# A change to a kernel

A Trainium2 kernel in raw Bass. Each change is traced through the code before it is run; then its result is given, and at the end why.

## The inputs

The reference program's inputs, by name, type and shape:

~~~text
L0_attn_inputs: float32 [4, 2048, 256]
L0_attn_rotation_params: float32 [16, 16]
L0_attn_entangle_params: float32 [16, 16]
L0_ffn_W_r: float32 [256, 256]
L0_ffn_W_k: float32 [256, 256]
L0_ffn_W_v: float32 [256, 256]
L0_ffn_mu_r: float32 [256]
L0_ffn_mu_k: float32 [256]
L1_attn_wq: float32 [256, 256]
L1_attn_wk: float32 [256, 256]
L1_attn_wv: float32 [256, 256]
L1_attn_w1: float32 [1024, 256]
L1_attn_b1: float32 [1024]
L1_attn_w2: float32 [256, 1024]
L1_attn_b2: float32 [256]
L1_attn_g1: float32 [256]
L1_attn_be1: float32 [256]
L1_attn_g2: float32 [256]
L1_attn_be2: float32 [256]
L1_ffn_w_gate: int32 [768, 256]
L1_ffn_w_up: int32 [768, 256]
L1_ffn_w_down: int32 [256, 768]
~~~

## The kernel

This version passes the check below. Parts that the changes do not touch are left out, as marked.

~~~python
import concourse.bass as bass
from concourse import mybir
from concourse.alu_op_type import AluOpType as ALU
from contextlib import ExitStack
F32, FP16, I32 = mybir.dt.float32, mybir.dt.float16, mybir.dt.int32
ACT = mybir.ActivationFunctionType
AX = mybir.AxisListType
P = 128
B, T, C = 4, 2048, 256
EPS = 1e-5
H, D = 16, 16
NHD = B * H
BB = T // P
NB = B * BB
BANK = 512
QC = T // BANK
GH = P // D
GROUPS = NHD // GH
# ... lines 19 to 21 left out
ROUNDS = QC
ROUND_AT, GENERAL_AT = 8, 8
PARTS = 3
STRIP = 64
PARTS_MAX = 2
BIAS = 2 * D
LAST = 3 * D
COPIES = (0, STRIP)
OPERAND_SCALE, LOW_SCALE, MAX_SCALE = 2.0 ** 2, 2.0 ** 11, 2.0 ** 15
TINY = 1e-30
SAFE = 75.0
PROBS = 4
XBUFS = 2
QUARTERS = 4
NORM_AT = ROUNDS
UNITS = [[0], [1]] + [[g, g + 1] for g in range(2, GROUPS, 2)]
# ... lines 38 to 42 left out
CB = T // N
K4 = N // P
KC = C // P
F1, F2 = 1024, 768
M1, M2 = F1 // P, F2 // P
HG, DG = 4, 32
# ... lines 49 to 54 left out
FLOAT_WEIGHTS = (("wr", KC, C), ("wk", KC, C), ("wv", KC, C), ("aq", KC, C), ("akv", KC, 2 * C), ("w1", KC, F1), ("w2", M1, C),
                 ("mu_r", 1, KC), ("mu_k", 1, KC), ("b1", 1, M1))
INT_WEIGHTS = (("wg", KC, F2), ("wu", KC, F2), ("wd", M2, C))
ROWS = ("b2", "g1", "be1", "g2", "be2")
FLOAT_COLS = sum(k * n for _, k, n in FLOAT_WEIGHTS)
INT_COLS = sum(k * n for _, k, n in INT_WEIGHTS)
# ... lines 61 to 96 left out
class Chain:
    def __init__(self, eng, sem, base=0):
        self.eng, self.sem, self.base, self.n = eng, sem, base, 0
    def done(self, ins):
        ins.then_inc(self.sem, 1)
        self.n += 1
    def wait(self):
        self.eng.wait_ge(self.sem, self.base + self.n)
    def link(self, ins):
        self.done(ins)
        self.wait()
# ... lines 108 to 112 left out
def softmax_attention(nc, x_in, rot, ent, floats, ints, rows, weight_mem, row_mem, narrow, ident, heads_out, W, x2_dram, n2_dram, q_dram, kv_sums, layer_sem):
    with ExitStack() as ctx:
        sb = lambda n, s, d=F32: ctx.enter_context(nc.sbuf_tensor(n, s, d))
        sem = lambda n: ctx.enter_context(nc.semaphore(n))
        xs = sb("xs", [P, XBUFS * BB, C])
        result = sb("result", [P, 2, BB, D])
        identb = sb("identb", [P, P], FP16)
        neghalf = sb("neghalf", [P, BB])
        rot_row, ent_row = sb("rot_row", [P, C]), sb("ent_row", [P, C])
        width, root, inverse_root = sb("width", [P, KC]), sb("root", [P, KC]), sb("inverse_root", [P, KC])
        rot_col, ent_col = sb("rot_col", [P, KC]), sb("ent_col", [P, KC])
        q_factor, k_factor = sb("q_factor", [P, KC]), sb("k_factor", [P, KC])
        stats, mv, ve, rstd = sb("stats", [P, BB, 6]), sb("mv", [P, BB, 2]), sb("ve", [P, BB]), sb("rstd", [P, BB])
# ... lines 126 to 131 stand in the diff
        qk = sb("qk", [P, 2, BANK])
        parts = sb("parts", [P, 2 * PARTS, BANK], FP16)
        qT = [sb(f"qT{i}", [P, T], FP16) for i in range(2)]
        kT = [sb(f"kT{i}", [P, T], FP16) for i in range(2)]
        vals = [sb(f"vals{i}", [P, BB, 32]) for i in range(2)]
        sums = sb("sums", [P, BANK])
        recip = sb("recip", [P, QC, QC])
        chunk_max, neg_max = sb("chunk_max", [P, BB, QC]), sb("neg_max", [P, BB])
        max_split = sb("max_split", [P, BB, P], FP16)
# ... lines 141 to 153 left out
        split_dram = nc.dram_tensor("split_dram", [GROUPS, 2 * PARTS, P, T], FP16, kind="Internal").ap()
        ps = ctx.enter_context(nc.psum_tensor("ps", [P, 8, BANK], F32))
        SCORES = [ps[:, 2 * s:2 * s + 2, :].rearrange("p a n -> p (a n)") for s in range(SLOTS)]
        ACC = ps[:, 6, :]
# ... lines 158 to 168 stand in the diff
        scores_ready, exps_done, probs_free = sem("scores_ready"), sem("exps_done"), sem("probs_free")
        acc_free, sums_ready, result_full, recip_ready, result_read = (sem(n) for n in ("acc_free", "sums_ready", "result_full", "recip_ready", "result_read"))
        max_full, max_free, max_ready, max_step = sem("max_full"), sem("max_free"), sem("max_ready"), sem("max_step")
        heads_stored = [sem(f"heads_stored{i}") for i in range(2)]
        waited = sem("waited")
        fr_step, fr_full, fr_read = sem("fr_step"), sem("fr_full"), sem("fr_read")
        def norm_here(group, e):
            return (group // KC + 1) * QUARTERS + e - NORM_AT if group % KC == 0 and group // KC + 1 < B and NORM_AT <= e < NORM_AT + QUARTERS else None
        def bounds_here(group, e):
            for unit in UNITS[1:]:
                at = group - unit[0] + 1, e - ROUNDS
# ... lines 180 to 182 left out
        def parts_of(group, r):
            return probs[:, r, :].bitcast(FP16)[:, 0:2 * PARTS * BANK].rearrange("p (s n) -> p s n", s=2 * PARTS) if group == 0 else parts[:, :, :]
        MAX_USES = BB * QC + 2
# ... lines 186 to 211 stand in the diff
                    sp.wait_ge(scores_ready, (head - 1) * HALVES)
                src = split_dram[bass.ds(group, 1), :, e * D:(e + 1) * D, :].rearrange("g s p t -> (g s) p t")
                for at in COPIES:
                    sp.dma_start(qT[buf][at:at + 2 * D, :], src[0:2]).then_inc(qk_loaded[buf], 16)
# ... lines 216 to 221 stand in the diff
                for stored in heads_stored:
                    sp.wait_ge(stored, 16 * (c // CB + 1) * H // 2)
                if c > 0:
# ... lines 225 to 240 left out
                    sp.wait_ge(layer_sem("q_done"), c - 1)
                    sp.dma_start(q_dram[c - 2], flat(fr_q)).then_inc(layer_sem("q_stored"), 16)
            def store_result(head, buf):
# ... lines 244 to 257 stand in the diff
                    if e + 1 < GH:
                        load_operands(head + 1, group, e + 1)
                    elif not last:
# ... lines 261 to 266 stand in the diff
                        store_round(group + 1, e)
                    if e == 1 and group % KC == 0 and XBUFS <= group // KC + 1 < B:
                        load_x(group // KC + 1)
                    for step in steps_in(head, ROUND_AT, BB):
# ... lines 271 to 281 left out
        def _(pool):
            pool.memset(neghalf[:, :], -0.5).then_inc(pool_init, 1)
            for m in (ident, identb):
                pool.memset(m[:, :], 0.0).then_inc(pool_init, 1)
            pool.wait_ge(pool_init, 3)
            for m in (ident, identb):
                pool.affine_select(out=m[:, :], in_=m[:, :], compare_op=ALU.not_equal, fill=1.0, base=0,
                                   pattern=[[-1, P]], channel_multiplier=1).then_inc(consts, 1)
            def inverse_std(n):
                blocks = slice(n % QUARTERS * QC, (n % QUARTERS + 1) * QC)
                pool.wait_ge(var_ready, n + 1)
                pool.tensor_tensor(rstd[:, blocks], ve[:, blocks], neghalf[:, blocks], ALU.pow).then_inc(rstd_ready, 1)
# ... lines 294 to 301 stand in the diff
                    if at == here and 0 <= c - lag < EARLY:
                        pool.wait_ge(layer_sem("ve_" + l), c - lag + 1)
                        ve, rstd = (fr_ve_n2, fr_rstd_n2) if l == "n2" else (fr_ve[l], fr_rstd[l])
# ... lines 305 to 310 stand in the diff
                for step in steps_in(head, 0, GENERAL_AT):
                    front(step)
                if norm_here(group, e) is not None:
                    inverse_std(norm_here(group, e))
                if bounds_here(group, e) is not None and bounds_here(group, e)[1]:
                    widest_of(unit_of(bounds_here(group, e)[0] * GH))
                for step in steps_in(head, GENERAL_AT, BB):
# ... lines 318 to 321 left out
        def _(pe):
            pe.wait_ge(consts, 2)
            pe.sem_inc(probs_free, PROBS)
            pe.sem_inc(acc_free, 1)
            pe.sem_inc(max_free, 1)
            pe.sem_inc(result_read, 1)
            def turn_round(group, r):
                pe.wait_ge(round_staged, group * ROUNDS + r + 1)
                for k in range(QC):
                    last = nc.tensor.transpose(TURN[:, k * P:(k + 1) * P], staged[:, k, :], ident[:, :])
                last.then_inc(round_full, 1)
            def half_scores(i, slot, buf):
                j, half = i // 2, i % 2
                for n in range(2):
                    q0 = half * T // 2 + n * BANK
                    rows = slice(COPIES[n], COPIES[n] + STRIP)
                    last = nc.tensor.matmul(SCORES[slot][:, n * BANK:(n + 1) * BANK], kT[buf][rows, j * P:(j + 1) * P],
                                            qT[buf][rows, q0:q0 + BANK], start=True, stop=True)
# ... lines 340 to 346 stand in the diff
                    for c in range(QC):
                        pe.wait_ge(max_free, head * MAX_USES + k * QC + c + 1)
                        nc.tensor.matmul(TURN, qT[buf][:, bass.ds(k * P, P)], kT[buf][:, c * BANK:(c + 1) * BANK],
                                         start=True, stop=True).then_inc(max_full, 1)
                pe.wait_ge(max_ready, head + 1)
                for r in range(2):
                    pe.wait_ge(max_free, head * MAX_USES + BB * QC + r + 1)
                    for k in range(BB // 2):
                        last = nc.tensor.transpose(TURNB[:, k * P:(k + 1) * P], max_split[:, r * BB // 2 + k, :], identb[:, :])
                    last.then_inc(max_full, 1)
# ... lines 357 to 363 stand in the diff
                turn_round(0, r)
            pe.wait_ge(round_read, ROUNDS)
            def first_scores(general):
                if general:
                    general_scores(0, 0, 0)
                else:
                    pe.sem_inc(max_full, MAX_USES)
# ... lines 371 to 375 left out
            def tok_out(dst, x, blk, w, k):
                return nc.tensor.matmul(dst, x[:, k, blk * P:(blk + 1) * P], w[:, k, :], start=(k == 0), stop=(k == KC - 1))
            def front(step, part, head, rounds):
# ... lines 379 to 386 left out
                half = TURN.rearrange("p (b n) -> p b n", b=2)[:, part, :]
                if stage in ("turn_n0", "turn_n1", "turn_u0", "turn_u1"):
                    src, ready = (fr_a, layer_sem("n1_done")) if stage[5] == "n" else (fr_u, layer_sem("u_done"))
# ... lines 390 to 396 left out
                if stage in ("mix_r0", "mix_r1"):
                    if part == 0:
                        pe.wait_ge(weights_loaded, 48)
# ... lines 400 to 435 left out
            def key_block(head, j):
                group, e, buf, last = head // GH, head % GH, head % 2, head + 1 == NHD
# ... lines 438 to 456 left out
            def next_scores(head, j):
                group, e, buf, last = head // GH, head % GH, head % 2, head + 1 == NHD
# ... lines 459 to 472 left out
            def second_half(head, general):
                if head + 1 < NHD and not general:
                    pe.sem_inc(max_full, MAX_USES)
# ... lines 476 to 484 left out
                if pieces(head, BB):
                    pe.wait_ge(fr_read, pieces(head, BB))
# ... lines 487 to 501 left out
            for i, unit in enumerate(UNITS):
                pe.wait_ge(flags_ready, i + 1)
                pe.sem_inc(waited, 1)
# ... lines 505 to 511 left out
        def _(act):
            def front(step):
                c, at = step // PERIOD, step % PERIOD
                if at == 7 and 0 <= c < EARLY:
                    act.wait_ge(layer_sem("r_mm"), c + 1)
                    nc.scalar.activation(flat(fr_a), flat(fr_a), ACT.Tanh, scale=0.5).then_inc(layer_sem("r_read"), 1)
                if at == 5 and 0 <= c - 1 < EARLY:
                    act.wait_ge(layer_sem("k_low"), c)
                    nc.scalar.activation(flat(fr_k), flat(fr_k), ACT.Exp).then_inc(layer_sem("k_exp_done"), 1)
# ... lines 521 to 526 stand in the diff
                    if half == 0:
                        for step in steps_in(group * GH + at // HALVES, j, j + 1):
                            front(step)
                    j = at // 2
                    if half == 0:
                        act.wait_ge(probs_free, group * GH * BB + j + 1)
                    act.wait_ge(scores_ready, group * GH * HALVES + at + 1)
                    nc.scalar.activation(probs[:, j % PROBS, half * T // 2:(half + 1) * T // 2], SCORES[slot_of(at)], ACT.Exp,
                                         scale=OPERAND_SCALE ** -2).then_inc(exps_done, 1)
        @block.vector
# ... lines 537 to 590 stand in the diff
                    ins = V.tensor_scalar(qk[:, i, :], TURN, factor[:, group % KC:group % KC + 1], None, ALU.mult)
                ins.then_inc(round_read, 1)
                dve.wait_ge(round_read, group * ROUNDS + r + 1)
                high, low, high_down = out[:, 0:PARTS + 1:PARTS, :], out[:, 1:2 * PARTS:PARTS + 1, :], out[:, 2:PARTS + 2:2, :]
                ch.link(V.tensor_copy(high, qk[:, :, :]))
                V.tensor_scalar(high_down, high, 1 / LOW_SCALE, None, ALU.mult)
                ch.link(V.tensor_tensor(qk[:, :, :], qk[:, :, :], high, ALU.subtract))
                ch.link(V.tensor_scalar(low, qk[:, :, :], LOW_SCALE, None, ALU.mult))
                dve.sem_inc(parts_ready, 1)
            def bounds(group, last):
                unit = unit_of(group * GH)
                first = (group - UNITS[unit][0]) * GH
                ch = Chain(dve, bound_step, group * 6 + unit)
                for at in range(0, GH, GH // 2):
                    heads = slice(first + at, first + at + GH // 2)
# ... lines 606 to 609 left out
                if last:
                    V.tensor_reduce(widest[:, 0, :], bound[:, 0:first + GH, :].rearrange("p h k -> p (h k)"), AX.X, ALU.max).then_inc(bound_ready, 1)
                    dve.wait_ge(widest_ready, unit + 1)
                    ch.link(V.tensor_scalar(flags[:, unit:unit + 1], widest[:, 1, :], SAFE, None, ALU.is_gt))
                    dve.sem_inc(flags_ready, 1)
            def weights_of_group(group, at):
                first = group % KC * GH * D + at * D
                w = rot_row[:, first:first + GH // 2 * D]
                return w.rearrange("p (h d) -> p h d", h=GH // 2).unsqueeze(2).broadcast_to([P, GH // 2, BB, D])
            def prepare(head, group, e, general):
                buf = e % 2
# ... lines 621 to 626 left out
                else:
                    dve.sem_inc(bias_clear, 1)
                V.tensor_copy(vals[buf][:, :, 0:D], xs[:, bass.ds(group // KC % XBUFS * BB, BB), bass.ds(group % KC * P + e * D, D)]).then_inc(vals_ready, 1)
                if general:
                    with dve.Fori(0, BB) as k:
                        for c in range(QC):
                            dve.wait_ge(max_full, head * MAX_USES + k * QC + c + 1)
                            V.tensor_reduce(chunk_max[:, bass.ds(k, 1), c], TURN, AX.X, ALU.max).then_inc(max_free, 1)
                    dve.wait_ge(max_free, head * MAX_USES + BB * QC + 1)
# ... lines 636 to 640 left out
                    ch.wait()
                    for at in COPIES:
                        ch.done(V.scalar_tensor_tensor(cut(at, 1), neg_max[:, :], 1 / (len(COPIES) * MAX_SCALE), cut(at, 0), ALU.mult, ALU.subtract))
                    ch.wait()
                    dve.sem_inc(max_ready, 1)
                    dve.wait_ge(bias_clear, head + 1)
                    for r in range(2):
                        dve.wait_ge(max_full, head * MAX_USES + BB * QC + r + 1)
# ... lines 649 to 652 left out
                    dve.sem_inc(waited, 1)
                else:
                    dve.sem_inc(max_free, MAX_USES)
                    dve.sem_inc(max_ready, 1)
                    dve.sem_inc(max_step, MAX_STEPS)
                dve.wait_ge(bias_clear, head + 1)
                dve.wait_ge(vals_ready, head + 1)
                dve.sem_inc(operands_ready, 1)
            def finish(head, group, e):
                dve.wait_ge(probs_free, head * BB + BB + PROBS)
                V.tensor_copy(sums[:, :], ACC).then_inc(sums_ready, 1)
                dve.wait_ge(sums_ready, head + 1)
                dve.sem_inc(acc_free, 1)
                dve.wait_ge(result_full, head + 1)
                turned = TURN.rearrange("p (t c d) -> p t c d", t=QC, c=QC)
                V.reciprocal(recip[:, :, :], turned[:, :, :, D]).then_inc(recip_ready, 1)
                dve.wait_ge(recip_ready, head + 1)
                dst = result[:, e % 2, :, :].rearrange("p (c t) d -> p t c d", c=QC)
                if not (isinstance(head, int) and head < 2):
                    dve.wait_ge(heads_stored[e % 2], (group * (GH // 2) + e // 2) * 16)
                V.tensor_tensor(dst, turned[:, :, :, 0:D], recip[:, :, :].unsqueeze(3).broadcast_to([P, QC, QC, D]), ALU.mult).then_inc(result_read, 1)
# ... lines 674 to 687 left out
            def front_read(step):
                stage, c = piece_of(step)
                if stage is not None:
# ... lines 691 to 722 left out
                    fch.wait()
                    dve.sem_inc(fr_read, 1)
                    for last, name in (("mix_r1", layer_sem("r_mm")), ("mix_k1", layer_sem("k_act_done")), ("turn_u1", layer_sem("uT_done")), ("k1", layer_sem("k_low")), ("v1", layer_sem("v_read")), ("q1", layer_sem("q_low"))):
                        if stage == last:
                            dve.sem_inc(name, 1)
            def front_chain(step):
# ... lines 729 to 731 left out
                if at == 1 and 0 <= c < EARLY:
# ... lines 733 to 736 left out
                    fch.wait()
# ... lines 738 to 740 left out
                    fch.wait()
                    dve.sem_inc(layer_sem("mixed"), 1)
# ... lines 743 to 748 left out
                if at == 11 and 0 <= c < EARLY:
                    fch.link(front_apply("f", blk(fr_a), blk(fr_a), c))
                    fch.link(V.tensor_tensor(flat(fr_x), flat(fr_x), flat(fr_a), ALU.add))
                    dve.sem_inc(layer_sem("x2_done"), 1)
                    front_stats("x2", blk(fr_x), c)
                if at == 11 and 0 <= c - 1 < EARLY:
                    dve.wait_ge(layer_sem("k_exp_done"), c)
                    fch.link(V.tensor_tensor(flat(fr_k), flat(fr_k), flat(fr_q), ALU.add))
                    dve.sem_inc(layer_sem("k_feat_done"), 1)
                if at == 12 and 0 <= c < EARLY:
                    fch.link(front_apply("x2", blk(fr_a), blk(fr_x), c))
                    dve.sem_inc(layer_sem("n2_done"), 1)
# ... lines 761 to 763 left out
                if at == 13 and 0 <= c < EARLY:
# ... lines 765 to 769 left out
                    dve.sem_inc(layer_sem("u_done"), 1)
                if at == 17 and 0 <= c - 1 < EARLY:
                    dve.wait_ge(layer_sem("q_exp_done"), c)
                    fch.link(V.tensor_tensor(flat(fr_q), flat(fr_q), flat(fr_k), ALU.add))
                    dve.sem_inc(layer_sem("q_done"), 1)
# ... lines 775 to 783 left out
                    fch.link(V.tensor_tensor(fr_x[:, :, :].rearrange("p k (h d) -> p k h d", h=H), fr_x[:, :, :].rearrange("p k (h d) -> p k h d", h=H),
                                             fr_attn.rearrange("p h k d -> p k h d"), ALU.add))
                    front_stats("x1", blk(fr_x), n)
# ... lines 787 to 796 stand in the diff
                last_group = group + 1 == GROUPS
                turning = e < ROUNDS and not last_group
                if turning:
                    stage_round(group + 1, e)
# ... lines 801 to 803 left out
                if turning:
                    read_round(group + 1, e)
                if head == FRONT_FIRST - 1:
                    dve.wait_ge(weights_loaded, 48)
                    for i, mu in enumerate(("mu_r", "mu_k")):
                        fch.done(V.tensor_scalar(one_minus_mu[:, i, :], W[mu][:, 0, :], -1.0, 1.0, ALU.mult, ALU.add))
                    fch.done(V.memset(fr_n1T[:, :, 0:1], 0.0))
                    fch.done(V.memset(fr_v[:, :, :, P:P + 1], 1.0))
# ... lines 812 to 818 stand in the diff
                    V.tensor_copy(here, here.bitcast(I32)).then_inc(weights_ready, 1)
                    dve.wait_ge(weights_ready, 1)
# ... lines 821 to 824 left out
            def second_half(head, general):
# ... lines 826 to 830 left out
                steps = steps_in(head, GENERAL_AT, BB)
# ... lines 832 to 837 left out
                for step in steps[-1:]:
                    front_chain(step)
# ... lines 840 to 845 stand in the diff
                for head in heads:
                    first_half(head)
# ... lines 848 to 886 left out
def phase_of(streams):
    first, last = set("012"), set("lmabc")
    return "drain" if first.isdisjoint(streams) else "fill" if last.isdisjoint(streams) else "all"
# ... lines 890 to 906 left out
    for first, end, streams in loops():
# ... lines 908 to 912 left out
def later_layers(nc, heads_in, x_in, W, W16, int_weights, narrow, ident, x2_dram, n2_dram, q_dram, kv_sums, sem, out):
    with ExitStack() as ctx:
        sb = lambda n, s, d=F32: ctx.enter_context(nc.sbuf_tensor(n, s, d))
# ... lines 916 to 937 left out
        stats = {l: sb(f"stats_{l}", [P, K4, 6]) for l in norms}
# ... lines 939 to 943 left out
        neghalf = sb("neghalf_k4", [P, K4])
        one_minus_mu = sb("one_minus_mu", [P, 2, KC])
        ps = ctx.enter_context(nc.psum_tensor("layers_ps", [P, 8, BANK], F32))
        banks = lambda a, n: ps[:, a:a + n, :]
        wide = lambda a, n: ps[:, a:a + n, :].rearrange("p a n -> p (a n)")
        blocks = lambda a: ps[:, a:a + 2, :].rearrange("p a (b n) -> p (a b) n", b=2)
# ... lines 950 to 990 left out
        def _(pool):
            for name, count in UNCOUNTED:
                pool.sem_inc(sem(name), count * EARLY)
            pool.memset(neghalf[:, :], -0.5).then_inc(sem("pool_ready"), 1)
            pool.wait_ge(sem("pool_ready"), 1)
            def inverse_std(l):
                def f(c, past):
                    pool.wait_ge(sem("ve_" + l), c + 1)
                    pool.tensor_tensor(rstd[l][:, :], ve[l][:, :], neghalf[:, :], ALU.pow).then_inc(sem("rstd_" + l), 1)
                return f
            def n2(c, past):
                pool.wait_ge(sem("ve_n2"), c + 1)
                pool.tensor_tensor(rstd_n2[:, :], ve_n2[:, :], neghalf[:, :], ALU.pow).then_inc(sem("rstd_n2"), 1)
            def add_b2(c, past):
                pool.wait_ge(sem("x3_done"), c + 1)
                pool.wait_ge(sem("o_normed"), c)
                pool.tensor_tensor(o[:, :, :], x3[:, :, :], W["b2"].unsqueeze(1).broadcast_to([P, K4, C]), ALU.add).then_inc(sem("x3_b2_done"), 1)
# ... lines 1008 to 1011 left out
        def _(pe):
# ... lines 1013 to 1129 left out
            def proj(k):
                def f(c, past):
                    pe.wait_ge(sem("gelu_done"), c * M1 + M1)
                    tok_out(blocks(6)[:, k, :], hT, k, W["w2"], M1).then_inc(sem("proj_mm"), 1)
# ... lines 1134 to 1154 left out
            def down(blk, exact16):
                def f(c, past):
# ... lines 1157 to 1159 left out
                    dst = blocks(4)[:, blk, :]
# ... lines 1161 to 1180 left out
        def _(act):
            A = nc.scalar.activation
            def mix(c, past):
                act.wait_ge(sem("mix_mm"), c + 1)
                act.wait_ge(sem("carried"), c + 1)
                A(n1T[:, :, 1:N + 1], banks(0, 2), ACT.Copy).then_inc(sem("n1T_done"), 1)
            def mix_r(c, past):
                act.wait_ge(sem("r_mm"), c + 1)
                act.wait_ge(sem("x2_done"), c)
                A(flat(r_gate), wide(4, 2), ACT.Tanh, scale=0.5).then_inc(sem("r_read"), 1)
# ... lines 1191 to 1196 left out
            def turn_u(c, past):
                act.wait_ge(sem("uT_mm"), c + 1)
                act.wait_ge(sem("q_mm"), c)
                A(uT[:, :, :], banks(0, 2), ACT.Copy).then_inc(sem("uT_done"), 1)
            def attn_v(c, past):
                act.wait_ge(sem("v2_mm"), c + 1)
                act.wait_ge(sem("kv_mm"), c)
                A(v_ones[:, :, :, 0:P], blocks(4).rearrange("p k (g n) -> p k g n", g=KC), ACT.Copy).then_inc(sem("v_read"), 1)
            def k_exp(c, past):
                act.wait_ge(sem("k_low"), c + 1)
                A(k_feat[:, :, :], k_feat[:, :, :], ACT.Exp).then_inc(sem("k_exp_done"), 1)
            def q_exp(c, past):
                act.wait_ge(sem("q_low"), c + 1)
                A(q[:, :, :], q[:, :, :], ACT.Exp).then_inc(sem("q_exp_done"), 1)
            def turn_y(c, past):
                act.wait_ge(sem("yT_mm"), c + 1)
                act.wait_ge(sem("fc_mm"), c * M1)
                A(yT[:, :, :], banks(0, 2), ACT.Copy).then_inc(sem("yT_done"), 1)
            def fc(half):
                def f(c, past):
                    if half == 0:
                        act.wait_ge(sem("proj_mm"), c * K4)
                    for i in range(half * M1 // 2, (half + 1) * M1 // 2):
                        act.wait_ge(sem("fc_mm"), c * M1 + i + 1)
                        A(hT[:, i, :], ps[:, 6 + i % 2, :], ACT.Gelu, bias=W["b1"][:, 0, i:i + 1]).then_inc(sem("gelu_done"), 1)
                return f
            def turn_n4(exact16):
                def f(c, past):
                    act.wait_ge(sem("nT_mm"), c + 1)
                    act.wait_ge(sem("up_mm"), c * M2)
                    if exact16:
                        A(n4T16[:, 0, :, :], banks(0, 2), ACT.Copy, scale=NORM_SCALE).then_inc(sem("n4_high"), 1)
# ... lines 1229 to 1268 left out
        def _(dve):
            V = nc.vector
            setup = Chain(dve, sem("setup"))
# ... lines 1272 to 1282 left out
            def norm_stats(l, src, c, eps=EPS):
                ch = Chain(dve, sem("stats_" + l), c * 2)
                for k in range(K4):
                    ins = V.bn_stats(stats[l][:, k, :], src(k))
                ch.link(ins)
                dve.sem_inc(sem("waited"), 1)
                for k in range(K4):
                    ins = V.bn_aggr(mv[l][:, k, :], stats[l][:, k, :])
                ch.link(ins)
                V.tensor_scalar(ve[l][:, :], mv[l][:, :, 1], eps, None, ALU.add).then_inc(sem("ve_" + l), 1)
            def norm_apply(l, dst, src, c):
                dve.wait_ge(sem("rstd_" + l), c + 1)
                for k in range(K4):
                    ins = V.tensor_scalar(dst(k), src(k), mv[l][:, k, 0:1], rstd[l][:, k:k + 1], ALU.subtract, ALU.mult)
                return ins
# ... lines 1298 to 1378 left out
            def diag(c, past):
                dve.wait_ge(sem("msg_mm"), c * K4)
                for h in range(HG):
                    rows = slice(h * DG, (h + 1) * DG)
                    src = kv_sums[rows, bass.ds(c // CB, 1), :].rearrange("p a (g n) -> p (a g) n", g=KC)
# ... lines 1384 to 1435 left out
            def up(m, exact16):
                def f(c, past):
# ... lines 1438 to 1441 left out
                    dst = gate[:, m % 2, :] if exact16 else gated[:, m, :]
# ... lines 1443 to 1475 left out
def transformer(nc, x, rot, ent, floats, ints, rows, out):
    with ExitStack() as ctx:
        sb = lambda n, s: ctx.enter_context(nc.sbuf_tensor(n, s, F32))
# ... lines 1479 to 1483 left out
        weight_mem = sb("weight_mem", [P, FLOAT_COLS + INT_COLS])
        row_mem = sb("row_mem", [P, len(ROWS), C])
        ident = sb("ident", [P, P])
# ... lines 1487 to 1489 left out
        W, at = {}, 0
# ... lines 1491 to 1496 left out
        W16, at = {"all": int_weights.bitcast(FP16)[:, 0:INT_COLS]}, 0
# ... lines 1498 to 1529 left out
~~~

## The check

Each version is built for the chip and then run in the instruction-level simulator with its race detector on. The run must end, and the outputs must be finite and agree with the reference within bounds. A version can fail by a data race, a semaphore race, a deadlock, NaN or inf, wrong values, a read of memory that it has not written, or a refusal by the build. The simulator fills memory that was never written with NaN and refuses most reads of bytes that still belong to an earlier tile.

## Change 1, to the kernel above

~~~diff
--- before.py
+++ after.py
@@ -126,6 +126,7 @@
         weighted = sb("weighted", [P, GH // 2, BB, D])
         bound, widest = sb("bound", [P, 2 * GH, BB]), sb("widest", [P, 2, 1])
         flags = sb("flags", [P, len(UNITS)], I32)
+        warm = sb("warm", [P, 1])
         widest_weight = sb("widest_weight", [P, 2])
         probs = sb("probs", [P, PROBS, T])
         staged = sb("staged", [P, QC, P])
@@ -158,11 +159,12 @@
         TURN = ps[:, 7, :]
         TURNB = TURN.bitcast(FP16)
         rot_loaded, weights_loaded, weights_ready, widest_weight_ready = sem("rot_loaded"), sem("weights_loaded"), sem("weights_ready"), sem("widest_weight_ready")
-        x_loaded = [sem(f"x_loaded{b}") for b in range(B)]
+        x_loaded, x_first = sem("x_loaded"), [sem(f"x_first{part}") for part in range(3)]
+        X_PARTS = (slice(0, QC), slice(QC, 2 * QC), slice(2 * QC, BB))
         pool_init, consts, setup_step, root_ready = sem("pool_init"), sem("consts"), sem("setup_step"), sem("root_ready")
         var_ready, rstd_ready, normed, norm_step = sem("var_ready"), sem("rstd_ready"), sem("normed"), sem("norm_step")
         round_staged, round_full, round_read, split_step, parts_ready = (sem(n) for n in ("round_staged", "round_full", "round_read", "split_step", "parts_ready"))
-        split_stored = sem("split_stored")
+        split_stored, keys_stored = sem("split_stored"), sem("keys_stored")
         bound_step, bound_ready, widest_ready, flags_ready = sem("bound_step"), sem("bound_ready"), sem("widest_ready"), sem("flags_ready")
         qk_loaded = [sem(f"qk_loaded{i}") for i in range(2)]
         bias_clear, vals_ready, operands_ready = sem("bias_clear"), sem("vals_ready"), sem("operands_ready")
@@ -186,26 +188,39 @@
         MAX_STEPS = 5
         SPLIT_STEPS = 3
         LOADS = len(COPIES) * 4 * 16
-        WIDTH_READY = 1 + 4 * len(COPIES) + 2 + 3
+        CLEARED = 4 * len(COPIES)
+        WIDTH_READY = CLEARED + 2 + 1 + 2 + 3
+        CONSTANTS = 3 + 2 * len(COPIES)
+        operands_loads = lambda group, e: (group * (GH // 2) + e // 2 + 1) * LOADS + (0 if e % 2 else (ROUNDS - 1) * LOADS)
         block = ctx.enter_context(nc.Block())
         @block.sync
         def _(sp):
-            for dst, src in ((rot_row, rot), (ent_row, ent)):
-                sp.dma_start(dst[:, :], src.rearrange("h d -> (h d)").partition_broadcast(P)).then_inc(rot_loaded, 16)
-            for dst, src in ((rot_col, rot), (ent_col, ent)):
-                for half in range(KC):
-                    sp.dma_start(dst[:, half:half + 1], src[half * GH:(half + 1) * GH, :].rearrange("h d -> (h d)").unsqueeze(1)).then_inc(rot_loaded, 16)
+            for blocks, loaded in zip(X_PARTS, x_first):
+                sp.dma_start(xs[:, blocks, :], x_in[0].rearrange("(k p) c -> p k c", p=P)[:, blocks, :]).then_inc(loaded, 16)
             def load_x(b):
                 if b >= XBUFS:
                     sp.wait_ge(vals_ready, (b - XBUFS + 1) * H)
-                sp.dma_start(xs[:, b % XBUFS * BB:(b % XBUFS + 1) * BB, :], x_in[b].rearrange("(k p) c -> p k c", p=P)).then_inc(x_loaded[b], 16)
+                sp.dma_start(xs[:, b % XBUFS * BB:(b % XBUFS + 1) * BB, :], x_in[b].rearrange("(k p) c -> p k c", p=P)).then_inc(x_loaded, 16)
             def store_round(group, r):
                 sp.wait_ge(parts_ready, group * ROUNDS + r + 1)
                 sp.dma_start(split_dram[bass.ds(group, 1), :, :, r * BANK:(r + 1) * BANK].rearrange("g s p t -> p (g s) t"),
                              parts_of(group, r)).then_inc(split_stored, 16)
+            def first_queries(r):
+                cols = slice(r * BANK, (r + 1) * BANK)
+                sp.wait_ge(parts_ready, r + 1)
+                sp.dma_start(split_dram[0, 0:PARTS, :, cols].rearrange("s p t -> p s t"), parts_of(0, r)[:, 0:PARTS, :]).then_inc(split_stored, 16)
+                src = split_dram[0, 0:PARTS, 0:D, cols]
+                sp.wait_ge(split_stored, (r + 1) * 16)
+                sp.sem_inc(waited, 1)
+                for at in COPIES:
+                    sp.dma_start(qT[0][at:at + 2 * D, cols], src[0:2]).then_inc(qk_loaded[0], 16)
+                    sp.dma_start(qT[0][at + LAST:at + LAST + D, cols], src[2:PARTS]).then_inc(qk_loaded[0], 16)
             def load_operands(head, group, e):
                 buf = e % 2
-                if e == 0:
+                if head == 1:
+                    sp.wait_ge(keys_stored, ROUNDS * 16)
+                    sp.sem_inc(waited, 1)
+                if e == 0 and group > 0:
                     sp.wait_ge(split_stored, (group + 1) * ROUNDS * 16)
                     sp.sem_inc(waited, 1)
                 if not (isinstance(head, int) and head < 2):
@@ -216,6 +231,10 @@
                     sp.dma_start(qT[buf][at + LAST:at + LAST + D, :], src[2:PARTS]).then_inc(qk_loaded[buf], 16)
                     sp.dma_start(kT[buf][at:at + 2 * D, :], src[PARTS:PARTS + 2]).then_inc(qk_loaded[buf], 16)
                     sp.dma_start(kT[buf][at + LAST:at + LAST + D, :], src[PARTS + 2:2 * PARTS]).then_inc(qk_loaded[buf], 16)
+            def load_weights():
+                sp.dma_start(weight_mem[:, 0:FLOAT_COLS], floats).then_inc(weights_loaded, 16)
+                sp.dma_start(weight_mem[:, FLOAT_COLS:].bitcast(I32), ints).then_inc(weights_loaded, 16)
+                sp.dma_start(row_mem[:, :, :].rearrange("p a c -> p (a c)"), rows.partition_broadcast(P)).then_inc(weights_loaded, 16)
             heads_v = heads_out.rearrange("(b h) p (q n) -> b q p h n", b=B, q=CB)
             x_v = x_in.rearrange("b (q k p) c -> (b q) p k c", q=CB, p=P)
             def load_front(c):
@@ -244,14 +263,10 @@
                 sp.wait_ge(result_read, head + 2)
                 sp.dma_start(heads_out[bass.ds(head, 1)].rearrange("a p n -> p (a n)"),
                              result[:, buf, :, :].rearrange("p k d -> p (k d)")).then_inc(heads_stored[buf], 16)
-            for b in range(XBUFS):
+            for b in range(1, XBUFS):
                 load_x(b)
             for r in range(ROUNDS):
-                store_round(0, r)
-            load_operands(0, 0, 0)
-            sp.dma_start(weight_mem[:, 0:FLOAT_COLS], floats).then_inc(weights_loaded, 16)
-            sp.dma_start(weight_mem[:, FLOAT_COLS:].bitcast(I32), ints).then_inc(weights_loaded, 16)
-            sp.dma_start(row_mem[:, :, :].rearrange("p a c -> p (a c)"), rows.partition_broadcast(P)).then_inc(weights_loaded, 16)
+                first_queries(r)
             def group_of_heads(group, last):
                 for e in range(GH):
                     head = group * GH + e
@@ -261,6 +276,8 @@
                         load_operands(head + 1, group + 1, 0)
                     if not (isinstance(head, int) and head == 0):
                         store_result(head - 1, (e + 1) % 2)
+                    if head == 1:
+                        load_weights()
                     for step in steps_in(head, 0, ROUND_AT):
                         front(step)
                     if e < ROUNDS and not last:
@@ -294,8 +311,6 @@
             def widest_of(unit):
                 pool.wait_ge(bound_ready, unit + 1)
                 pool.partition_all_reduce(widest[:, 1, :], widest[:, 0, :], P, bass.bass_isa.ReduceOp.max).then_inc(widest_ready, 1)
-            pool.wait_ge(setup_step, WIDTH_READY)
-            pool.tensor_tensor(inverse_root[:, :], width[:, :], neghalf[:, 0:KC], ALU.pow).then_inc(root_ready, 1)
             def front(step):
                 c, at = step // PERIOD, step % PERIOD
                 for here, lag, l in ((10, 0, "f"), (11, 0, "x2"), (12, 0, "n2"), (IN0, -1, "attn"), (IN1, -1, "x1")):
@@ -305,6 +320,9 @@
                         pool.tensor_tensor(rstd[:, :], ve[:, :], neghalf[:, 0:K4], ALU.pow).then_inc(layer_sem("rstd_" + l), 1)
             for quarter in range(QUARTERS):
                 inverse_std(quarter)
+                if quarter == 0:
+                    pool.wait_ge(setup_step, WIDTH_READY)
+                    pool.tensor_tensor(inverse_root[:, :], width[:, :], neghalf[:, 0:KC], ALU.pow).then_inc(root_ready, 1)
             widest_of(0)
             for head in range(NHD):
                 group, e = head // GH, head % GH
@@ -340,7 +358,7 @@
                 last.then_inc(scores_ready, 1)
             def general_scores(head, group, e):
                 buf = e % 2
-                pe.wait_ge(qk_loaded[buf], (group * (GH // 2) + e // 2 + 1) * LOADS)
+                pe.wait_ge(qk_loaded[buf], operands_loads(group, e))
                 pe.wait_ge(bias_clear, head + 1)
                 pe.sem_inc(waited, 1)
                 with pe.Fori(0, BB) as k:
@@ -357,7 +375,7 @@
                 pe.wait_ge(max_free, (head + 1) * MAX_USES + 1)
             def operands(head, group, e):
                 pe.wait_ge(operands_ready, head + 1)
-                pe.wait_ge(qk_loaded[e % 2], (group * (GH // 2) + e // 2 + 1) * LOADS)
+                pe.wait_ge(qk_loaded[e % 2], operands_loads(group, e))
             for r in range(ROUNDS):
                 if r > 0:
                     pe.wait_ge(round_read, r)
@@ -521,6 +539,32 @@
                 if at == 16 and 0 <= c - 1 < EARLY:
                     act.wait_ge(layer_sem("q_low"), c)
                     nc.scalar.activation(flat(fr_q), flat(fr_q), ACT.Exp).then_inc(layer_sem("q_exp_done"), 1)
+            for dst, src in ((rot_col, rot), (ent_col, ent)):
+                for half in range(KC):
+                    act.dma_start(dst[:, half:half + 1], src[half * GH:(half + 1) * GH, :].rearrange("h d -> (h d)").unsqueeze(1)).then_inc(rot_loaded, 16)
+            for dst, src in ((rot_row, rot), (ent_row, ent)):
+                act.dma_start(dst[:, :], src.rearrange("h d -> (h d)").partition_broadcast(P)).then_inc(rot_loaded, 16)
+            act.wait_ge(pool_init, 3)
+            nc.scalar.activation(warm[:, :], neghalf[:, 0:1], ACT.Exp)
+            act.wait_ge(consts, 2)
+            act.wait_ge(setup_step, CLEARED)
+            for at in COPIES:
+                for t in kT:
+                    nc.scalar.activation(t[at + BIAS:at + BIAS + PARTS_MAX, :].rearrange("p (a n) -> p a n", n=P),
+                                         ident[at + BIAS:at + BIAS + PARTS_MAX, :].unsqueeze(1).broadcast_to([PARTS_MAX, T // P, P]),
+                                         ACT.Copy, scale=0.0, bias=MAX_SCALE).then_inc(pool_init, 1)
+            def first_keys(r):
+                cols = slice(r * BANK, (r + 1) * BANK)
+                act.wait_ge(parts_ready, r + 1)
+                act.dma_start(split_dram[0, PARTS:2 * PARTS, :, cols].rearrange("s p t -> p s t"), parts_of(0, r)[:, PARTS:2 * PARTS, :]).then_inc(keys_stored, 16)
+                src = split_dram[0, PARTS:2 * PARTS, 0:D, cols]
+                act.wait_ge(keys_stored, (r + 1) * 16)
+                act.sem_inc(waited, 1)
+                for at in COPIES:
+                    act.dma_start(kT[0][at:at + 2 * D, cols], src[0:2]).then_inc(qk_loaded[0], 16)
+                    act.dma_start(kT[0][at + LAST:at + LAST + D, cols], src[2:PARTS]).then_inc(qk_loaded[0], 16)
+            for r in range(ROUNDS):
+                first_keys(r)
             for group in range(GROUPS):
                 for at in range(GH * HALVES):
                     j, half = at % HALVES // 2, at % 2
@@ -537,54 +581,57 @@
         def _(dve):
             V = nc.vector
             setup = Chain(dve, setup_step)
-            setup.done(V.memset(max_split[:, :, :], 0.0))
             for at in COPIES:
-                for t in qT + kT:
+                for t in kT + qT:
                     setup.done(V.memset(t[at + BIAS:at + BIAS + D, :], 0.0))
             for t in vals:
                 setup.done(V.memset(t[:, :, :], 0.0))
-            dve.wait_ge(rot_loaded, 16 * (2 + 2 * KC))
-            setup.link(V.scalar_tensor_tensor(rot_col[:, :], rot_col[:, :], D ** -0.5, ent_col[:, :], ALU.mult, ALU.mult))
-            setup.link(V.scalar_tensor_tensor(width[:, :], rot_col[:, :], -1.0, rot_col[:, :], ALU.mult, ALU.max))
-            setup.link(V.tensor_scalar(width[:, :], width[:, :], TINY, None, ALU.max))
-            assert setup.n == WIDTH_READY
-            setup.done(V.scalar_tensor_tensor(rot_row[:, :], rot_row[:, :], D ** -0.5, ent_row[:, :], ALU.mult, ALU.mult))
+            setup.done(V.memset(max_split[:, :, :], 0.0))
+            setup.wait()
             for t in vals:
                 setup.done(V.memset(t[:, :, D:D + 1], 1.0))
-            for at in COPIES:
-                for t in kT:
-                    setup.done(V.memset(t[at + BIAS:at + BIAS + PARTS_MAX, :], MAX_SCALE))
-            dve.wait_ge(root_ready, 1)
-            setup.done(V.reciprocal(root[:, :], inverse_root[:, :]))
-            setup.link(V.scalar_tensor_tensor(k_factor[:, :], rot_col[:, :], OPERAND_SCALE, inverse_root[:, :], ALU.mult, ALU.mult))
-            setup.link(V.tensor_scalar(q_factor[:, :], root[:, :], OPERAND_SCALE, None, ALU.mult))
-            def norm_quarter(n):
+            def width_of_factors():
+                dve.wait_ge(rot_loaded, 16 * (2 + 2 * KC))
+                setup.link(V.scalar_tensor_tensor(rot_col[:, :], rot_col[:, :], D ** -0.5, ent_col[:, :], ALU.mult, ALU.mult))
+                setup.link(V.scalar_tensor_tensor(width[:, :], rot_col[:, :], -1.0, rot_col[:, :], ALU.mult, ALU.max))
+                setup.link(V.tensor_scalar(width[:, :], width[:, :], TINY, None, ALU.max))
+                assert setup.n == WIDTH_READY
+                setup.done(V.scalar_tensor_tensor(rot_row[:, :], rot_row[:, :], D ** -0.5, ent_row[:, :], ALU.mult, ALU.mult))
+            def factors_of_operands():
+                dve.wait_ge(root_ready, 1)
+                setup.done(V.reciprocal(root[:, :], inverse_root[:, :]))
+                setup.link(V.scalar_tensor_tensor(k_factor[:, :], rot_col[:, :], OPERAND_SCALE, inverse_root[:, :], ALU.mult, ALU.mult))
+                setup.link(V.tensor_scalar(q_factor[:, :], root[:, :], OPERAND_SCALE, None, ALU.mult))
+            def norm_stats(n):
                 ch = Chain(dve, norm_step, n * 2)
                 b, first = n // QUARTERS, n % QUARTERS * QC
-                blocks = range(first, first + QC)
-                x = lambda k: xs[:, b % XBUFS * BB + k, :]
-                dve.wait_ge(x_loaded[b], 16)
-                for k in blocks:
-                    ins = V.bn_stats(stats[:, k, :], x(k))
+                if b == 0:
+                    dve.wait_ge(x_first[min(n, 2)], 16)
+                else:
+                    dve.wait_ge(x_loaded, b * 16)
+                for k in range(first, first + QC):
+                    ins = V.bn_stats(stats[:, k, :], xs[:, b % XBUFS * BB + k, :])
                 ch.link(ins)
-                for k in blocks:
+                for k in range(first, first + QC):
                     ins = V.bn_aggr(mv[:, k, :], stats[:, k, :])
                 ch.link(ins)
                 V.tensor_scalar(ve[:, first:first + QC], mv[:, first:first + QC, 1], EPS, None, ALU.add).then_inc(var_ready, 1)
+            def norm_apply(n):
+                b, first = n // QUARTERS, n % QUARTERS * QC
+                x = lambda k: xs[:, b % XBUFS * BB + k, :]
                 dve.wait_ge(rstd_ready, n + 1)
-                for k in blocks:
+                for k in range(first, first + QC):
                     ins = V.tensor_scalar(x(k), x(k), mv[:, k, 0:1], rstd[:, k:k + 1], ALU.subtract, ALU.mult)
                 ins.then_inc(normed, 1)
                 dve.wait_ge(normed, n + 1)
-            def split_round(group, r):
-                stage_round(group, r)
-                read_round(group, r)
             def stage_round(group, r):
                 V.tensor_copy(staged[:, :, :], xs[:, bass.ds(group // KC % XBUFS * BB + r * QC, QC), bass.ds(group % KC * P, P)]).then_inc(round_staged, 1)
-            def read_round(group, r):
+            def read_round(group, r, stage_next=False):
                 ch = Chain(dve, split_step, (group * ROUNDS + r) * SPLIT_STEPS)
                 out = parts_of(group, r)
                 dve.wait_ge(round_full, group * ROUNDS + r + 1)
+                if stage_next:
+                    stage_round(group, r + 1)
                 if group > 0:
                     dve.wait_ge(split_stored, (group * ROUNDS + r) * 16)
                 for i, factor in enumerate((q_factor, k_factor)):
@@ -787,10 +834,19 @@
                 if at == IN2:
                     fch.link(front_apply("x1", blk(fr_a), blk(fr_x), n))
                     dve.sem_inc(layer_sem("n1_done"), 1)
-            for quarter in range(QUARTERS):
-                norm_quarter(quarter)
+            norm_stats(0)
+            width_of_factors()
+            norm_stats(1)
+            norm_apply(0)
+            stage_round(0, 0)
+            norm_stats(2)
+            norm_apply(1)
+            factors_of_operands()
+            norm_stats(3)
+            norm_apply(2)
+            norm_apply(3)
             for r in range(ROUNDS):
-                split_round(0, r)
+                read_round(0, r, r + 1 < ROUNDS)
             bounds(0, True)
             def first_half(head):
                 group, e = head // GH, head % GH
@@ -812,7 +868,8 @@
                     fch.done(V.memset(fr_v[:, :, :, P + 1:P + 2], 0.0))
                     fch.wait()
                 if norm_here(group, e) is not None:
-                    norm_quarter(norm_here(group, e))
+                    norm_stats(norm_here(group, e))
+                    norm_apply(norm_here(group, e))
                 if last_group and e == 1:
                     dve.wait_ge(weights_loaded, 48)
                     here = weight_mem[:, FLOAT_COLS:]
@@ -840,6 +897,7 @@
             def unit_of_heads(unit, general):
                 heads = [group * GH + e for group in unit for e in range(GH)]
                 if heads[0] == 0:
+                    dve.wait_ge(pool_init, CONSTANTS)
                     prepare(0, 0, 0, general)
                 else:
                     second_half(heads[0] - 1, general)
~~~

### Trace

1. Hunks in order.
- `warm` [P,1] is added. `x_loaded` becomes one semaphore beside three `x_first`, with `X_PARTS` 0:4, 4:8, 8:16. `keys_stored` is added.
- `CLEARED`, `WIDTH_READY`, `CONSTANTS` and `operands_loads` are (re)defined.
- SP loads x[0] in three parts. `first_queries` stores and reloads q per round, and `load_operands` gets new waits.
- `load_weights` moves to head 1.
- Pool computes `inverse_root` after `inverse_std(0)`.
- PE waits on `operands_loads`.
- ACT issues the rot/ent loads, a warm Exp, the kT bias rows by Copy, and `first_keys`.
- DVE setup is reordered, the norm is split in two, `read_round` may stage the next round, and there is a `pool_init` wait before `prepare(0...)`.

2. Setup counts. `for at in COPIES: for t in kT + qT` gives 2*4 = 8 memsets, equal to `CLEARED`. The two vals memsets make 10 and `max_split` makes 11. `setup.wait()` waits for 11. The ones columns of vals make 13, and the three links make 14, 15 and 16. `WIDTH_READY` = 8+2+1+2+3 = 16, so the assert holds. `rot_row` makes 17, and the later links in `factors_of_operands` wait past it, before `bounds(0, True)` reads `rot_row`.

3. Can another increment meet ACT's `wait_ge(setup_step, 8)`? Only DVE's setup chain increments it, and its first eight are the kT/qT memsets on a strict FIFO engine. ACT's write to kT rows 32:34 and 96:98 therefore follows the zeroing of rows 32:48 and 96:112.

4. `pool_init`: Pool increments it three times, and ACT adds 2*2 = 4 only after its own `wait_ge(pool_init, 3)`. Pool's wait for 3 therefore cannot be met by ACT's increments. `CONSTANTS` = 3+4 = 7. DVE waits for 7 before `prepare(0, 0, 0, general)`, whose `bias_clear` and `operands_ready` release PE. `unit_of_heads` has that wait on both the general and the plain path, so kT bias rows are complete before a matmul reads them.

5. Is the ACT Copy legal? The input `ident[at+32:at+34]` is [2,128] broadcast to [2,16,128], the output is [2,16,128], and start partitions are 32 and 96 on both sides. `act.wait_ge(consts, 2)` covers `ident`. The value is 0*x + 32768, exact in fp16 and below its largest finite value. The Trainium skill's page ScalarE: Activation LUTs says scale and bias may be immediates. The warm Exp reads `neghalf` after `pool_init` 3 and writes `warm`, which nothing reads.

6. rot loads. Four column DMAs and two row DMAs give 96, and DVE waits for 16*(2+2*2) = 96. Their order does not matter for a full total. ACT issues them before any wait.

7. x loads. `norm_stats(n)` for b = 0 waits `x_first[min(n, 2)]`: n=0 blocks 0:4, n=1 blocks 4:8, n=2 and 3 both in 8:16. For b=1, n = 4..7 at heads 4..7 wait for 16. Could `load_x(2)` add partial counts first? It waits for `vals_ready` 16, which DVE reaches at head 15, after those waits. `load_x(3)` waits for 32, while the b=2 waits for 32 come at heads 20..23. Each wait has only its own loads outstanding.

8. Norm order on DVE is stats 0, width, stats 1, apply 0, stage 0, stats 2, apply 1, factors, stats 3, apply 2, apply 3. Chain bases 0, 2, 4, 6 match two links per quarter. `normed` goes 1, 2, 3, 4 in call order. `stage_round(0, 0)` reads blocks 0:4, which apply 0 has finished and waited for.

9. Does Pool deadlock with this? Pool does quarter 0 on `var_ready` 1, then waits for setup 16, which DVE reaches in `width_of_factors` without any Pool result. It then serves quarters 1, 2 and 3. DVE's `norm_apply(0)` needs only quarter 0, and `root_ready` is raised before quarter 1. No cycle appears.

10. Early staging. In `read_round(0, r, True)` DVE waits for `round_full` r+1, so the transposes have read `staged`, and then overwrites it for r+1. May PE overwrite TURN while DVE still reads it? PE has `pe.wait_ge(round_read, r)` for r > 0, and round r+1 of TURN waits for DVE's factor multiplies. At r = 3 the flag is false, so `round_staged` ends at 4.

11. `first_queries`. The parts layout is: high at 0 and 3, low at 1 and 5, high_down at 2 and 4, so 0:3 is q and 3:6 is k. SP stores 0:3 and waits (r+1)*16 with one store outstanding, then reloads columns r. ACT does the same with 3:6 on `keys_stored`. DRAM rows are disjoint between the two; the next store's columns are disjoint from the reload in flight. The DMA page of the Trainium skill asks for the full completion semaphore between dependent DMAs, and both queues have it.

12. Loads into buffer 0: per round SP adds 2*2*16 = 64 and ACT 64, four rounds 512. `operands_loads(0, 0)` = 128 + 3*128 = 512. Head 2 gives 256+384 = 640. Head 1 gives 128, head 3 gives 256. For group 1, e=0: 5*128+384 = 1024, and buffer 0 has had 512 + 4*128 = 1024. Head 2's load waits for `scores_ready` of head 0, so its increments cannot help the wait for 512.

13. Head 1 reads all six parts. SP has waited `split_stored` 64, and `if head == 1` adds `keys_stored` 64. Group 1's wait is 128: 64 from queries plus 4*16. DVE's `read_round(1, r)` waits 64+16r, which covers the previous store from `parts`. Are heads integers in `head == 1`? Pool and ACT use Python ranges, and SP's `head` comes from `range(GH)`; SP's call is left out, but `steps_in(head, ...)` and `e < ROUNDS` are used the same way.

14. `probs` slots 0..3 hold group 0's parts. Could ACT's first exp overwrite slot 0 while SP's store still reads it? ACT has waited its own key stores to 64. SP's stores finish before the matching qT loads issue, PE waits for all 512 before scores, and ACT waits for `scores_ready`. That chain closes it.

15. `load_weights` now follows `store_result(0)`. DVE waits for 48 at head `FRONT_FIRST - 1` and PE in its front piece. The value of `FRONT_FIRST` is left out, but the front waits for the stored heads of a whole batch. SP reaches the load once head 0 is finished. No printed earlier use of `weight_mem` exists.

16. Space grows by one float per partition and the semaphores by one net. The totals are left out.

17. Nothing printed leaves an access or a count open. The riskiest new access is the split transfer of group 0 through `probs` on two queues, closed by `operands_loads(0, 0)` = 512 before `scores_ready`. The remaining doubt is the builder's treatment of the Copy bias and the left-out waits. The forecast is a pass.

Verdict before the run: it passes the check (chance of passing: 85 in 100).

### Result

The version passed the check. It also gave the right result on a Trainium2 chip.

## Why change 1 passed

A near version failed with a data race:

~~~text
RaceCondition: Single-core race (core 0)
READ(ident) without proper synchronization with prior op WRITE(ident) which is Pool instruction #9, but this READ is only synchronized with Pool instructions through #7.
Prior Instruction I-919 :  PL TensorScalarAffineSelect out=[dt.float32@ident_set:[[128, 128], [1, 128]]] in=[R[Pool_val_1065353216_920], dt.float32@ident_set:[[128, 128], [1, 128]]] base=0 pattern=[[-1, 128]] channel_multiplier=1 compare_op=AluOpType.not_equal fill_value=nan  update:S[consts]++1
[cut]
~~~

From that version to this one (the hunks that bear on the fault; 3 others are left out):

~~~diff
--- before.py
+++ after.py
@@ -546,4 +547,5 @@
             act.wait_ge(pool_init, 3)
             nc.scalar.activation(warm[:, :], neghalf[:, 0:1], ACT.Exp)
+            act.wait_ge(consts, 2)
             act.wait_ge(setup_step, CLEARED)
             for at in COPIES:
@@ -552,15 +554,16 @@
                                          ident[at + BIAS:at + BIAS + PARTS_MAX, :].unsqueeze(1).broadcast_to([PARTS_MAX, T // P, P]),
                                          ACT.Copy, scale=0.0, bias=MAX_SCALE).then_inc(pool_init, 1)
-            def load_first_operands(r):
+            def first_keys(r):
                 cols = slice(r * BANK, (r + 1) * BANK)
-                src = split_dram[0, :, 0:D, cols]
-                act.wait_ge(split_stored, (r + 1) * 16)
+                act.wait_ge(parts_ready, r + 1)
+                act.dma_start(split_dram[0, PARTS:2 * PARTS, :, cols].rearrange("s p t -> p s t"), parts_of(0, r)[:, PARTS:2 * PARTS, :]).then_inc(keys_stored, 16)
+                src = split_dram[0, PARTS:2 * PARTS, 0:D, cols]
+                act.wait_ge(keys_stored, (r + 1) * 16)
                 act.sem_inc(waited, 1)
-                act.dma_start(qT[0][STRIP:STRIP + 2 * D, cols], src[0:2]).then_inc(qk_loaded[0], 16)
-                act.dma_start(qT[0][STRIP + LAST:STRIP + LAST + D, cols], src[2:PARTS]).then_inc(qk_loaded[0], 16)
-                act.dma_start(kT[0][STRIP:STRIP + 2 * D, cols], src[PARTS:PARTS + 2]).then_inc(qk_loaded[0], 16)
-                act.dma_start(kT[0][STRIP + LAST:STRIP + LAST + D, cols], src[PARTS + 2:2 * PARTS]).then_inc(qk_loaded[0], 16)
+                for at in COPIES:
+                    act.dma_start(kT[0][at:at + 2 * D, cols], src[0:2]).then_inc(qk_loaded[0], 16)
+                    act.dma_start(kT[0][at + LAST:at + LAST + D, cols], src[2:PARTS]).then_inc(qk_loaded[0], 16)
             for r in range(ROUNDS):
-                load_first_operands(r)
+                first_keys(r)
             for group in range(GROUPS):
                 for at in range(GH * HALVES):
~~~

The weak spot is ACT's new Copy into the kT bias rows. Its input is `ident[at + BIAS:at + BIAS + PARTS_MAX, :]`, which Pool writes twice: a `memset` that increments `pool_init`, then an `affine_select` that increments `consts`. `act.wait_ge(pool_init, 3)` covers only the memsets, and `act.wait_ge(setup_step, CLEARED)` covers only DVE's clears. `act.wait_ge(consts, 2)` orders the read after both selects, since exactly two increments of `consts` exist.

The near version lacks that one line before the same Copy. Its message names WRITE(ident) by I-919, `TensorScalarAffineSelect`, Pool instruction #9, with `update:S[consts]++1`, and says the READ is synchronized only through #7. The reader's id is cut off; it is likely this Copy. The other differing lines shown replace ACT's loads of the `STRIP` copies of q and k by its storing and loading of the keys, and do not touch `ident`; three hunks are left out.

The rule comes from the message and the skill pages: engines run unsynchronized, so a read needs a wait that covers the last write. With `scale=0.0` the Copy gives MAX_SCALE for any finite input, so the near version's race might leave the values unchanged; not run.

The trace in hindsight. The forecast was right. Step 5 decided it: "`act.wait_ge(consts, 2)` covers `ident`" is the order whose absence made the near version fail. Step 4 closes the write side with 3+4 = 7 before `prepare`. Recounted: setup 8, 11, 13, 16; buffer 0 loads 512, 640, 1024; `split_stored` 64 and 128; all hold.

Step 13 rests on a left-out call for `head` being a plain integer, step 15 on the unprinted `FRONT_FIRST`, and step 16 on unprinted totals. The pass settles these for the checker, together with step 17's doubt about the Copy bias, and the chip run gave the right result too. Step 17 ranked the split transfer as riskiest; the near version's failure lay at the `ident` read.

To carry over. When work moves to another engine and gains an input tile, find the last instruction that writes that tile and check that the new reader has a wait that covers that write, directly or through another engine that has waited for it. A wait on the earlier memset of the same tile does not cover it, even if a zero scale hides the input's value.
